# A change to a kernel

A Trainium2 kernel in raw Bass. Each change is traced through the code before it is run; then its result is given, and at the end why.

## The inputs

The reference program's inputs, by name, type and shape:

~~~text
x: float32 [12500, 256]
src: int32 [212500]
dst: int32 [212500]
edge_weight: float32 [212500]
L0_ffn_gamma: float32 [256]
L0_ffn_beta: float32 [256]
L0_ffn_Wr: float32 [256, 8]
L0_ffn_br: float32 [8]
L0_ffn_W1: float32 [8, 256, 512]
L0_ffn_b1: float32 [8, 512]
L0_ffn_W2: float32 [8, 512, 256]
L0_ffn_b2: float32 [8, 256]
~~~

## The kernel

This version passes the check below. Parts that the changes do not touch are left out, as marked.

~~~python
import numpy as np
import concourse.bass as bass
from concourse import mybir
from contextlib import ExitStack
F32 = mybir.dt.float32
F32R = mybir.dt.float32r
BF16 = mybir.dt.bfloat16
I32 = mybir.dt.int32
U32 = mybir.dt.uint32
ALU = mybir.AluOpType
ACT = mybir.ActivationFunctionType
AX = mybir.AxisListType
P = 128
N, D = 12500, 256
NEDGE = 212500
E, H = 8, 512
EPS = 1e-5
KD, KH = D // P, H // P
# ... lines 19 to 24 stand in the diff
ROUNDS = -(-EBLK * EROWS // PICK)
G = 7
TILES = -(-N // P)
GROUPS = TILES // G
PARTS = ((0, 4), (4, G))
PAIRS = [(s, min(s + 2, G)) for s in range(0, G, 2)]
NP = len(PAIRS)
LAST = N - (TILES - 1) * P
CAP = (TILES + 1) * P
# ... lines 34 to 40 left out
SB = 4
PIECES = E * KD
ZB = 4
def wait_from(engine, sem, value):
    if not isinstance(value, int) or value > 0:
        engine.wait_ge(sem, value)
def used(g, q):
    return NP * g + max(q - 1, 0)
def wait_apart(engine, sem, value, apart):
    engine.wait_ge(sem, value)
    engine.sem_inc(apart, 1)
# ... lines 52 to 55 left out
def experts(nc, engine, tile_expert, i):
    _, numbers = nc.values_load_multi_w_load_instructions(
        tile_expert[0:1, bass.ds(4 * i, 8)], engines=(engine.engine,), min_val=0, max_val=E - 1,
        skip_runtime_bounds_check_because="the table is cut off at the last expert")
    return numbers
class Steps:
    def __init__(self, engine, sem, start):
        self.engine, self.sem, self.start, self.n = engine, sem, start, 0
    def did(self, ins):
        ins.then_inc(self.sem, 1)
        self.n += 1
    def wait(self, apart=None):
        self.engine.wait_ge(self.sem, self.start + self.n)
        if apart is not None:
            self.engine.sem_inc(apart, 1)
    def then(self, ins):
        self.did(ins)
        self.wait()
def build(nc, x, src, dst, edge_weight, gamma, beta, Wr, br, W1, b1, W2, b2, out):
    ctx = ExitStack()
    with ctx:
        def sb(name, shape, dt):
            return ctx.enter_context(nc.sbuf_tensor(name, shape, dt))
        def sem(name):
            return ctx.enter_context(nc.semaphore(name))
        slots = nc.dram_tensor("slots", [SLOTS, ROW], F32, kind="Internal").ap()
        b1_dram = nc.dram_tensor("b1_dram", [E, H], F32, kind="Internal").ap()
        w1h = sb("w1h", [P, E, KD, H], F32R)
        w1l = sb("w1l", [P, E, KD, H], F32R)
        w2h = sb("w2h", [P, E, KH, D], F32R)
        w2l = sb("w2l", [P, E, KH, D], F32R)
        XG = G * D
        arena_x = sb("arena_x", [P, 3 * XG], F32)
# ... lines 89 to 92 left out
        stage = [arena_z[:, i * H:(i + 1) * H] for i in range(3)] + [stage_more[:, :]]
        scaled = [arena_z[:, 3 * H:4 * H], arena_x[:, 2 * XG + 4 * D:2 * XG + 4 * D + H]]
        betb = arena_z[:, 4 * H:4 * H + KD * P].rearrange("p (k m) -> p k m", k=KD)
        table_id = arena_x[:, XG:XG + KD * D].rearrange("p (k d) -> p k d", k=KD)
        newer = arena_x[:, XG + KD * D:XG + 2 * KD * D].bitcast(I32).rearrange("p (k d) -> p k d", k=KD)
        hot_s = [arena_x[:, XG + (4 + i) * D:XG + (5 + i) * D] for i in range(2)]
        later = [arena_x[:, XG + 6 * D + i * P:XG + 6 * D + (i + 1) * P] for i in range(2)]
        hot_d = [arena_x[:, 2 * XG + 2 * i * D:2 * XG + 2 * (i + 1) * D].rearrange("p (a d) -> p a d", a=2) for i in range(2)]
        ECT = EBLK * EROWS
        place_raw = arena_z[0:EROWS, 0:ECOLS].bitcast(I32)
        diag_key = arena_z[:, 5 * H:5 * H + PICK * P].rearrange("p (j n) -> p j n", j=PICK)
        zg = [arena_z[:, b * G * ROW:(b + 1) * G * ROW].rearrange("p (s d) -> p s d", s=G) for b in range(2)]
        arena_s = sb("arena_s", [P, 2 * ECT], F32)
        score = arena_s[:, 0:ECT]
# ... lines 107 to 109 left out
        diag_no = junk[:, 0:PICK * P].rearrange("p (j n) -> p j n", j=PICK)
# ... lines 111 to 122 left out
        table = sb("table", [P, KD, D], F32)
        ident = sb("ident", [P, P], F32)
        ones = sb("ones", [P, P], F32)
        onesb = sb("onesb", [P, P], BF16)
        before = sb("before", [P, P], BF16)
        iota_d = sb("iota_d", [P, D], F32)
# ... lines 129 to 136 left out
        brb = sb("brb", [P, E], F32)
        lbias = sb("lbias", [P, E], F32)
        bet_e = sb("bet_e", [P, KD, E, E], F32)
        b1row = sb("b1row", [E, H], F32)
        top = sb("top", [P, PICK], F32)
        pkey = sb("pkey", [P, PICK], F32)
        pw = sb("pw", [P, PICK], F32)
        valid = sb("valid", [P, PICK], F32)
        tkey = sb("tkey", [P, PICK], I32)
        trow = sb("trow", [P, PICK], I32)
        tblock = sb("tblock", [P, PICK], I32)
        number = sb("number", [P, PICK], F32)
        first_no = sb("first_no", [P, 1], F32)
        pki = sb("pki", [P, PICK], I32)
        psi = sb("psi", [P, PICK], I32)
        pdi = sb("pdi", [P, PICK], I32)
        psf = sb("psf", [P, PICK], F32)
        pdf = sb("pdf", [P, PICK], F32)
        wanted = sb("wanted", [P, PICK], U32)
        beaten = sb("beaten", [P, PICK], F32)
        alive = sb("alive", [P, PICK], F32)
# ... lines 158 to 172 left out
        which = sb("which", [P, 2, G], F32)
# ... lines 174 to 178 left out
        gap = sb("gap", [P, G], F32)
# ... lines 180 to 201 left out
        psum = ctx.enter_context(nc.psum_tensor("psum", [P, 8, 512], F32))
        bank = [psum[:, i, :] for i in range(8)]
        s_const = sem("s_const")
        dve_passed = sem("dve_passed")
# ... lines 206 to 212 left out
        edge_step = sem("edge_step")
# ... lines 214 to 216 left out
        wanted_ready = sem("wanted_ready")
        weights_in = sem("weights_in")
        diag_ready = sem("diag_ready")
        rows_ready = sem("rows_ready")
        hot_ready = sem("hot_ready")
        new_ready = sem("new_ready")
        merged = sem("merged")
        table_ready = sem("table_ready")
        stage_in = [sem(f"stage_in{i}") for i in range(SB)]
        w_high = sem("w_high")
        w_product = sem("w_product")
        w_scaled = sem("w_scaled")
        w_low = sem("w_low")
        w_read = sem("w_read")
        bias_added = sem("bias_added")
# ... lines 232 to 234 left out
        lbias_ready = sem("lbias_ready")
        wrg_ready = sem("wrg_ready")
        scratch_ready = sem("scratch_ready")
        x_in = [[sem(f"x_in{i}_{h}") for h in range(2)] for i in range(2)]
# ... lines 239 to 241 left out
        x_scale_ready = sem("x_scale_ready")
        z_scale_ready = sem("z_scale_ready")
        xn_ready = sem("xn_ready")
# ... lines 245 to 283 left out
        @block.sync
        def _(sp):
            for i, a in enumerate((src, dst)):
                sp.dma_start(raw[i].bitcast(a.dtype), a.rearrange("(p c) -> p c", p=EROWS)).then_inc(raw_in, 16)
            sp.dma_start(wr[:, :, :], Wr.rearrange("(k p) e -> p k e", p=P)).then_inc(small_in, 16)
            with nc.allow_non_contiguous_dma(reason="two values a partition"):
                sp.dma_start(gam[:, :], gamma.rearrange("(k p) -> p k", p=P)).then_inc(small_in, 16)
                sp.dma_start(bet[:, :], beta.rearrange("(k p) -> p k", p=P)).then_inc(small_in, 16)
# ... lines 292 to 320 stand in the diff
                    sp.dma_start(xg[b][:, lo:hi, :], x_tiled[:, bass.ds(g * G + lo, hi - lo), :]).then_inc(x_in[b][h], 16)
                else:
                    sp.dma_start(xg[b][:, lo:hi - 1, :], x_tiled[:, g * G + lo:g * G + hi - 1, :]).then_inc(x_in[b][h], 16)
                    sp.dma_start(xg[b][0:LAST, G - 1, :], x[(TILES - 1) * P:N, :]).then_inc(x_in[b][h], 16)
            def turn_over(g, b, load=True, full=True):
                for h, (lo, hi) in enumerate(PARTS):
                    sp.wait_ge(g_added, NP * g + (hi + 1) // 2)
# ... lines 328 to 338 stand in the diff
                for u in range(2):
                    turn_over(2 * i + u, u)
            turn_over(GROUPS - 4, 0)
            turn_over(GROUPS - 3, 1, full=False)
            turn_over(GROUPS - 2, 0, load=False)
            lo, hi = PARTS[1]
            sp.wait_ge(g_added, NP * GROUPS)
            sp.dma_start(out_tiled[:, (GROUPS - 1) * G:(GROUPS - 1) * G + lo, :], x1g[:, 0:lo, :]).then_inc(x1_out[0], 16)
            sp.dma_start(out_tiled[:, (GROUPS - 1) * G + lo:TILES - 1, :], x1g[:, lo:G - 1, :]).then_inc(x1_out[1], 16)
# ... lines 348 to 350 left out
            sp.dma_start(slots[E * CAP:SLOTS, :].rearrange("(n p) d -> p n d", p=P),
                         filler[:, :].unsqueeze(1).to_broadcast([P, SPARE, ROW])).then_inc(filled, 16)
            sp.wait_ge(tables_ready, 1)
            for e in range(E):
                r = sp.value_load(tail_i[0:1, e:e + 1], min_val=0, max_val=E * CAP)
                sp.dma_start(slots[bass.ds(r, P), :], filler[:, :]).then_inc(filled, 16)
# ... lines 357 to 363 left out
            def load_z(i, u):
                r = sp.value_load(tile_i[0:1, 1, bass.ds(4 * i + u, 1)], min_val=0, max_val=SLOTS - P)
                sp.dma_start(zin[u % ZB][:, :], slots[bass.ds(r, P), :]).then_inc(z_in[u % ZB], 16)
# ... lines 367 to 370 left out
            sp.dma_start(b1all, b1_dram.rearrange("(a e) h -> a e h", a=1).to_broadcast([P, E, H])).then_inc(bias_in, 16)
            sp.dma_start(b2all, b2.rearrange("(a e) d -> a e d", a=1).to_broadcast([P, E, D])).then_inc(bias_in, 16)
            with sp.Fori(1, NT // ZB) as i:
# ... lines 374 to 378 left out
        def _(pool):
            for i in range(EBLK):
                lo, hi = i * P, min((i + 1) * P, ECOLS)
                pool.iota(place_raw[:, lo:hi], pattern=[[0, hi - lo]], base=(ROW0 << 20) + (i << 16), channel_multiplier=1 << 20)
# ... lines 383 to 385 left out
            pool.memset(ident[:, :], 0.0).then_inc(s_const, 1)
            pool.memset(onesb[:, :], 1.0)
            pool.memset(before[:, :], 1.0).then_inc(s_const, 1)
            pool.wait_ge(s_const, 3)
            pool.affine_select(out=ident[:, :], in_=ident[:, :], compare_op=ALU.not_equal, fill=1.0,
                               base=0, pattern=[[-1, P]], channel_multiplier=1)
            pool.affine_select(out=before[:, :], in_=before[:, :], compare_op=ALU.is_gt, fill=0.0,
                               base=0, pattern=[[1, P]], channel_multiplier=-1)
            pool.memset(ones[:, :], 1.0)
            pool.memset(table[:, :, :], 0.0)
            pool.memset(bet_e[:, :, :, :], 0.0)
            pool.iota(first_no[:, :], pattern=[[0, 1]], base=1 - ROW0 * ECOLS, channel_multiplier=1, allow_small_or_imprecise_dtypes=True)
            pool.memset(score, 0.0).then_inc(score_zeroed, 1)
# ... lines 399 to 408 left out
            def low(ready, c, target, full, high):
                wait_apart(pool, ready, c, pool_passed)
                pool.tensor_tensor(target, full, high, ALU.subtract).then_inc(w_low, 1)
            pool.wait_ge(block_turned, EBLK)
            pool.memset(table_id[:, :, :], 0.0).then_inc(scratch_ready, 1)
            def fetch(r):
                wait_apart(pool, wanted_ready, r + 1, pool_passed)
                for j in range(PICK):
                    pool.indirect_dma_start(pw[:, j:j + 1], None, edge_weight.rearrange("(n a) -> n a", a=1),
                                            bass.IndirectOffsetOnAxis(ap=wanted[:, j:j + 1], axis=0)).then_inc(weights_in, 16)
            fetch(0)
            with pool.Fori(0, E) as e:
                for k in range(KD):
                    wait_apart(pool, w_high, 2 * e + k + 1, pool_passed)
# ... lines 423 to 430 left out
            most = pool.value_load(n_max[0:1, 0:1], min_val=0, max_val=ECT)
# ... lines 432 to 447 left out
            def scatter_add(i, u):
                b = u % 2
                wait_apart(pool, y_ready[b], 2 * i + u // 2 + 1, pool_passed)
                before = 32 * i + 16 * ((u + 1) // 2)
                if isinstance(i, int):
                    wait_from(pool, y_out[1 - b], before)
                else:
                    wait_apart(pool, y_out[1 - b], before, pool_passed)
                pool.indirect_dma_start(out[:, :], bass.IndirectOffsetOnAxis(ap=yid[u][:, 0:1], axis=0),
                                        ysb[b][:, :], None, compute_op=ALU.add).then_inc(y_out[b], 16)
# ... lines 458 to 468 left out
        def _(pe):
# ... lines 470 to 473 left out
            for i in range(EBLK):
                m = P if i < EBLK - 1 else ELAST
                nc.tensor.transpose(bank[i // 4][0:m, (i % 4) * P:(i % 4) * P + EROWS],
                                    key_raw[:, i * P:i * P + m], ident[0:EROWS, 0:EROWS]).then_inc(block_turned, 1)
            pe.wait_ge(block_out, 4)
            pe.wait_ge(n_edge_ready, 1)
            nc.tensor.transpose(bank[5][0:1, 0:P], n_edge[:, :], ident[:, :]).then_inc(n_edge_turned, 1)
# ... lines 481 to 484 left out
            def bias_product(e):
                for k in range(KD):
                    n = KD * e + k
                    pe.wait_ge(stage_in[n % SB], 16 * (n // SB) + 16)
                    nc.tensor.matmul(bank[7][0:E, :], bet_e[:, k, e, :], stage[n % SB], start=(n == 0), stop=(n == PIECES - 1)).then_inc(w_read, 1)
# ... lines 490 to 492 left out
            most = pe.value_load(n_max[0:1, 0:1], min_val=0, max_val=ECT)
            def picks(r, late=()):
                pe.wait_ge(diag_ready, r + 1)
# ... lines 496 to 498 left out
                last.then_inc(rows_ready, 1)
                for j in range(PICK):
                    if j < len(late):
                        bias_product(late[j])
                    pe.wait_ge(hot_ready, PICK * r + j + 1)
# ... lines 504 to 506 left out
                    last.then_inc(new_ready, 1)
# ... lines 508 to 517 left out
            def turn_x(g, q):
                pe.wait_ge(xn_ready, G * g + PAIRS[q][1])
                turn(PAIRS[q], xn, bank[q % 2]).then_inc(xT_mm, 1)
# ... lines 521 to 528 left out
            def turn_z(g, q, b):
                pe.wait_ge(z_ready, G * g + PAIRS[q][1])
                turn(PAIRS[q], zg[b], bank[4 + q % 2]).then_inc(zT_mm, 1)
# ... lines 532 to 544 left out
            def group(g, b, x_side=True, z_side=True, older=True):
                if x_side:
                    turn_x(g, 0)
                    turn_x(g, 1)
                    edge_product(g, 0)
                    turn_x(g, 2)
                    turn_x(g, 3)
                if older:
                    ranks(g - 2)
                if x_side:
                    edge_product(g, 1)
                if z_side:
                    turn_z(g - 1, 0, 1 - b)
                    turn_z(g - 1, 1, 1 - b)
                    logits(g - 1, 0)
                for q in range(2, NP):
                    if x_side:
                        edge_product(g, q)
                    if z_side:
                        turn_z(g - 1, q, 1 - b)
                        logits(g - 1, q - 1)
                if z_side:
                    logits(g - 1, NP - 1)
# ... lines 568 to 575 left out
            nc.tensor.matmul(bank[6][:, 0:E], onesb[:, :], earlier[:, :, G], start=True, stop=True).then_inc(count_mm, 1)
            pe.wait_ge(tables_ready, 1)
            pe.wait_ge(w_low, 2 * PIECES)
# ... lines 579 to 600 left out
            def down(i, u, e):
# ... lines 602 to 604 left out
                for k in range(KH):
                    for hs, ws in ((hh[b], w2h), (hh[b], w2l), (hl, w2h)):
                        last = nc.tensor.matmul(bank[6 + b][:, 0:D], hs[:, k * P:(k + 1) * P], ws[:, bass.ds(e, 1), k, :].rearrange("p a h -> p (a h)"),
                                                start=(k == 0 and ws is w2h and hs is not hl), stop=(k == KH - 1 and hs is hl))
# ... lines 609 to 625 left out
            with pe.Fori(1, NT // 4 - 1) as i:
# ... lines 627 to 633 left out
        def _(dve):
            v = nc.vector
            dve.wait_ge(raw_in, 32)
            t = Steps(dve, edge_step, 0)
            outer = junk[0:EROWS, 0:ECOLS]
            src_i, dst_i = raw[0].bitcast(I32), raw[1].bitcast(I32)
            t.did(v.tensor_tensor(outer, src_i, dst_i, ALU.max))
            t.then(v.scalar_tensor_tensor(out=src_i, in0=src_i, scalar=8, in1=dst_i, op0=ALU.logical_shift_left, op1=ALU.bitwise_or))
            dve.wait_ge(s_const, 1)
            t.then(v.tensor_tensor(src_i, src_i, place_raw, ALU.bitwise_or))
            v.scalar_tensor_tensor(out=key_raw, in0=outer, scalar=float(D), in1=key_raw, op0=ALU.is_lt, op1=ALU.mult).then_inc(keys_ready, 1)
# ... lines 645 to 648 left out
            for k in range(KD):
                v.tensor_scalar(wrg[:, k, :], wr[:, k, :], gam[:, k:k + 1], None, ALU.mult)
                v.tensor_copy(bet_e[:, k, :, :].rearrange("p a b -> p (a b)")[:, 0:E * E:E + 1], bet[:, k:k + 1].to_broadcast([P, E]))
                last = v.tensor_scalar(betb[:, k, :], ones[:, :], bet[:, k:k + 1], None, ALU.mult)
            last.then_inc(wrg_ready, 1)
            v.tensor_scalar(junk, score, 0.0, None, ALU.is_gt, ALU.add, accum_out=n_edge[:, :]).then_inc(n_edge_ready, 1)
            dve.wait_ge(n_edge_turned, 1)
            t.then(v.tensor_reduce(n_maxf[:, :], bank[5][0:1, 0:P], AX.X, ALU.max))
            v.tensor_copy(n_max[:, :], n_maxf[:, :]).then_inc(n_max_ready, 1)
# ... lines 658 to 730 stand in the diff
                return a.unsqueeze(2).to_broadcast([P, G, E])
            def rsqrt(t, a):
                u, w, r = var_u[:, a, :], rs_a[:, a, :], rs[:, a, :]
                t.wait()
                t.did(v.tensor_scalar(w.bitcast(I32), u.bitcast(I32), 1, None, ALU.arith_shift_right))
                yield
                t.wait()
                t.did(v.tensor_scalar(r.bitcast(I32), w.bitcast(I32), -1.0, float(0x5f3759df), ALU.mult, ALU.add))
                yield
                for _ in range(3):
                    t.wait()
                    t.did(v.tensor_tensor(w, r, r, ALU.mult))
                    yield
                    t.wait()
                    t.did(v.scalar_tensor_tensor(out=w, in0=w, scalar=-0.5, in1=u, op0=ALU.mult, op1=ALU.mult))
                    yield
                    t.wait()
                    t.did(v.scalar_tensor_tensor(out=r, in0=w, scalar=1.5, in1=r, op0=ALU.add, op1=ALU.mult))
                    yield
            def shifts(a, ready):
                v.scalar_tensor_tensor(out=shift[:, a, :], in0=mv[:, a, :, 0], scalar=-1.0, in1=rs[:, a, :], op0=ALU.mult, op1=ALU.mult).then_inc(ready, 1)
            def x_scales(g, b, loads=1, first=False):
                t = Steps(dve, x_step, X_STEPS * g)
                for s in range(G):
                    for h, (lo, hi) in enumerate(PARTS):
                        if s == lo:
                            dve.wait_ge(x_in[b][h], 8 * (g - b) + 16 * (loads if h == 1 else 1))
                    t.did(v.bn_stats(bn6[:, 1, s, :], xg[b][:, s, :]))
                    yield
                t.wait(apart=dve_passed)
                for s in range(G):
                    t.did(v.bn_aggr(mv[:, 1, s, :], bn6[:, 1, s, :]))
                    yield
                t.wait()
                t.did(v.tensor_scalar(var_u[:, 1, :], mv[:, 1, :, 1], 1.0, EPS, ALU.mult, ALU.add))
                yield
                if not first:
                    dve.wait_ge(xn_ready, G * g)
                for _ in rsqrt(t, 1):
                    yield
# ... lines 771 to 776 stand in the diff
                t.did(v.tensor_tensor(lg[:, :, :], bank[6][:, 0:G * E].rearrange("p (s e) -> p s e", s=G), over_tiles(lbias[:, :]), ALU.add))
                yield
                for k, l in ((0, lg), (1, lg2)):
                    t.wait()
                    t.did(v.tensor_reduce(best[:, k, :], l[:, :, :], AX.X, ALU.max))
                    yield
                    t.wait()
                    t.did(v.tensor_tensor(tmp8[:, :, :], l[:, :, :], over_experts(best[:, k, :]), ALU.is_equal))
                    yield
                    t.wait()
                    t.did(v.tensor_tensor(tmp8[:, :, :], tmp8[:, :, :], over_tiles(first_e[:, :]), ALU.mult))
                    yield
                    t.wait()
                    t.did(v.tensor_reduce(which[:, k, :], tmp8[:, :, :], AX.X, ALU.max))
                    yield
                    t.wait()
                    t.did(v.tensor_tensor(oh[:, k, :, :], over_tiles(first_e[:, :]), over_experts(which[:, k, :]), ALU.is_equal))
                    yield
                    if k == 0:
                        t.wait()
                        t.did(v.scalar_tensor_tensor(out=lg2[:, :, :], in0=oh[:, 0, :, :], scalar=-3.0e38, in1=lg[:, :, :], op0=ALU.mult, op1=ALU.add))
                        yield
                v.tensor_tensor(gap[:, :], best[:, 1, :], best[:, 0, :], ALU.subtract).then_inc(gap_ready, 1)
                t.wait()
                by_tile = chosen[:, :, 1:G + 1].rearrange("p e s -> p s e")
                t.did(v.tensor_tensor(by_tile, oh[:, 0, :, :], oh[:, 1, :, :], ALU.add))
                if not full:
                    t.did(v.tensor_scalar(rowok[:, :], rowok[:, :], float(LAST), None, ALU.is_lt))
                    t.wait()
                    t.did(v.tensor_scalar(chosen[:, :, G], chosen[:, :, G], rowok[:, :], None, ALU.mult))
                yield
                t.wait(apart=dve_passed)
                v.tensor_tensor_scan(out=earlier[:, :, :].rearrange("p e s -> p (e s)"), data0=running[:, :, :].rearrange("p e s -> p (e s)"),
                                     data1=chosen[:, :, :].rearrange("p e s -> p (e s)"), initial=0.0, op0=ALU.mult, op1=ALU.add).then_inc(chosen_ready, 1)
                yield
                t.did(v.tensor_copy(zg[b][:, :, D], tok[:, :]))
                t.did(v.tensor_scalar(zg[b][:, :, D + 1], which[:, 0, :], -1.0, float(E), ALU.mult, ALU.add))
                t.wait()
                t.did(v.tensor_scalar(tok[:, :], tok[:, :], float(G * P), None, ALU.add))
                assert t.n == ROUTE_STEPS or not full, t.n
                yield
            def place(g, b):
                t = Steps(dve, place_step, PLACE_STEPS * g)
                dve.wait_ge(rank_ready, g + 1)
                t.did(v.tensor_tensor(rank[:, :, :], bank[7][:, 0:G * E].rearrange("p (e s) -> p s e", e=E), over_tiles(base_e[:, :]), ALU.add))
                t.did(v.tensor_copy(chosen[:, :, 0], earlier[:, :, G]))
                dve.wait_ge(egap_ready, g + 1)
                t.did(v.tensor_scalar(esum[:, :], egap[:, :], 1.0, None, ALU.add))
                yield
                t.wait()
                t.did(v.reciprocal(wtop[:, :], esum[:, :]))
                t.did(v.tensor_tensor(tmp8b[:, :, :], oh[:, 0, :, :], rank[:, :, :], ALU.mult))
                yield
                t.wait()
                t.did(v.tensor_copy(zg[b][:, :, D + 2], wtop[:, :]))
                t.did(v.tensor_tensor(wsec[:, :], egap[:, :], wtop[:, :], ALU.mult))
                with nc.allow_low_precision(reason="summed in float32, whole numbers below 2^24"):
                    t.did(v.tensor_reduce(pos[b][:, 0, :], tmp8b[:, :, :], AX.X, ALU.add))
                yield
                t.wait()
                t.did(v.tensor_tensor(zg[b][:, :, D + 3], wsec[:, :], wtop[:, :], ALU.subtract))
                t.did(v.tensor_tensor(tmp8b[:, :, :], oh[:, 1, :, :], rank[:, :, :], ALU.mult))
                yield
                t.wait()
                with nc.allow_low_precision(reason="summed in float32, whole numbers below 2^24"):
                    v.tensor_reduce(pos[b][:, 1, :], tmp8b[:, :, :], AX.X, ALU.add).then_inc(routed, 1)
                assert t.n == PLACE_STEPS, t.n
            def group(g, b, first=False, last=False, loads=1):
                t = Steps(dve, stats_step, STATS_STEPS * g)
                scales = iter(()) if last else x_scales(g + 1, 1 - b, loads)
                router = iter(()) if first else route(g - 1, 1 - b)
                places = iter(()) if first or (isinstance(g, int) and g < 2) else place(g - 2, b)
                def fill(steps):
                    next(steps, None)
                if not first:
                    for _ in range(4):
                        fill(scales)
                for _ in places:
                    fill(scales)
                def add(q):
                    lo, hi = PAIRS[q]
                    if not first:
                        for h, part in enumerate(PARTS):
                            if lo == part[0]:
                                dve.wait_ge(x1_out[h], 16 * g)
                        dve.wait_ge(z_ready, G * (g - 1) + hi)
                    dve.wait_ge(g_ready, NP * g + q + 1)
                    v.tensor_tensor(x1g[:, lo:hi, :], bank[2 + q % 2][:, 0:(hi - lo) * D].rearrange("p (s d) -> p s d", d=D),
                                    xg[b][:, lo:hi, :], ALU.add).then_inc(g_added, 1)
                def stats(q):
                    dve.wait_ge(g_added, NP * g + q + 1)
                    for s in range(*PAIRS[q]):
                        t.did(v.bn_stats(bn6[:, 0, s, :], x1g[:, s, :]))
                        for _ in range(7 if q < 2 else 2):
                            fill(scales)
                add(0)
                add(1)
                for q in range(2, NP):
                    stats(q - 2)
                    add(q)
# ... lines 877 to 879 left out
                t.wait(apart=dve_passed)
# ... lines 881 to 884 left out
                t.wait()
                t.did(v.tensor_scalar(var_u[:, 0, :], mv[:, 0, :, 1], 1.0 + EPS, EPS * EPS, ALU.mult, ALU.add))
                fill(scales)
                fill(router)
                for _ in rsqrt(t, 0):
                    fill(scales)
                    fill(router)
                t.wait()
                shifts(0, z_scale_ready)
                for _ in scales:
                    pass
# ... lines 896 to 903 stand in the diff
                for u in range(2):
                    group(2 * i + u, u)
            group(GROUPS - 2, 0, loads=2)
            group(GROUPS - 1, 1, last=True)
            for _ in place(GROUPS - 2, 0):
                pass
            for _ in route(GROUPS - 1, 1, full=False):
                pass
            for _ in place(GROUPS - 1, 1):
                pass
            t = Steps(dve, count_step, 0)
            dve.wait_ge(count_mm, 1)
            t.then(v.tensor_copy(cnt[:, :], bank[6][:, 0:E]))
            t.did(v.tensor_tensor(tail_i[:, :], cnt[0:1, :], base_e[0:1, :], ALU.add))
            t.then(v.tensor_scalar(cnt_i[:, :], cnt[:, :], float(P - 1), None, ALU.add))
            t.then(v.tensor_scalar(tiles_i[:, :], cnt_i[:, :], 7, None, ALU.arith_shift_right))
            t.then(v.tensor_copy(tiles_f[:, :], tiles_i[:, :]))
            t.did(v.tensor_tensor_scan(out=ends[:, :], data0=ones[:, 0:E], data1=tiles_f[:, :], initial=0.0, op0=ALU.mult, op1=ALU.add))
            t.did(v.tensor_scalar(jump[:, :], tiles_f[:, :], float(-P), float(CAP), ALU.mult, ALU.add))
            t.then(v.tensor_scalar(tile_row[:, :], iota_d[:, 0:TABLE], float(P), None, ALU.mult))
            for e in range(E):
                t.did(v.scalar_tensor_tensor(out=tile_e[:, :], in0=iota_d[:, 0:TABLE], scalar=ends[:, e:e + 1], in1=tile_e[:, :], op0=ALU.is_ge, op1=ALU.add))
                t.then(v.tensor_scalar(tmp_t[:, :], iota_d[:, 0:TABLE], ends[:, e:e + 1], jump[:, e:e + 1], ALU.is_ge, ALU.mult))
                t.then(v.tensor_tensor(tile_row[:, :], tile_row[:, :], tmp_t[:, :], ALU.add))
            v.tensor_scalar(tile_i[:, 0, :], tile_e[0:1, :], float(E - 1), None, ALU.min)
            v.tensor_copy(tile_i[:, 1, :], tile_row[0:1, :]).then_inc(tables_ready, 1)
            def meta(i, u):
# ... lines 931 to 934 left out
                v.tensor_scalar(second[b][:, :], z[:, D + 1:D + 2], tile_e[:, bass.ds(j, 1)], None, ALU.not_equal).then_inc(meta_step, 1)
                dve.wait_ge(meta_step, j + 1)
                v.tensor_copy(yid[b][:, :], z[:, D:D + 1])
                v.scalar_tensor_tensor(out=ywt[b][:, :], in0=second[b][:, :], scalar=z[:, D + 3:D + 4], in1=z[:, D + 2:D + 3],
                                       op0=ALU.mult, op1=ALU.add).then_inc(meta_ready, 1)
            def x_low(i, u):
                b = u % 2
                dve.wait_ge(xh_ready, 4 * i + u + 1)
                v.tensor_tensor(xl[b][:, :], bank[b][:, 0:D], xh[b][:, :].bitcast(F32), ALU.subtract).then_inc(xl_ready, 1)
            def h_low(i, u):
# ... lines 945 to 947 left out
                v.tensor_tensor(hl[:, :], bank[4 + b][:, :], hh[b][:, :].bitcast(F32), ALU.subtract).then_inc(hl_ready, 1)
            def h_bias(i, u, e):
# ... lines 950 to 952 left out
                v.tensor_tensor(hact[b], bank[2 + b], b1all[:, bass.ds(e, 1), :].rearrange("p a h -> p (a h)"), ALU.add).then_inc(h_added, 1)
            def y_bias(i, u, e):
# ... lines 955 to 957 left out
                v.tensor_tensor(ysum[b], bank[6 + b][:, 0:D], b2all[:, bass.ds(e, 1), :].rearrange("p a d -> p (a d)"), ALU.add).then_inc(y_added, 1)
# ... lines 959 to 978 left out
            with dve.Fori(1, NT // 4 - 1) as i:
# ... lines 980 to 986 left out
        def _(act):
            def copy(out_, in_):
                return nc.scalar.activation(out_, in_, ACT.Copy)
            act.wait_ge(s_const, 4)
            act.wait_ge(score_zeroed, 1)
            tv = score.rearrange("p (b r) -> p b r", b=EBLK)
            for q in range(4):
                hi = min(4 * q + 4, EBLK)
                act.wait_ge(block_turned, hi)
                full = hi - 4 * q - (1 if q == 3 else 0)
                bv = bank[q].rearrange("p (b r) -> p b r", b=4)
                ins = copy(tv[:, 4 * q:4 * q + full, :], bv[:, 0:full, 0:EROWS])
                if q == 3:
                    ins = copy(tv[0:ELAST, EBLK - 1, :], bv[0:ELAST, full, 0:EROWS])
                ins.then_inc(block_out, 1)
            act.wait_ge(small_in, 80)
            def high1(i, b):
                e, k = 2 * i + b // 2, b % 2
                act.wait_ge(stage_in[b], 16 * i + 16)
                nc.scalar.activation(w1h[:, bass.ds(e, 1), k, :].rearrange("p a h -> p (a h)"), stage[b], ACT.Copy,
                                     scale=gam[:, k:k + 1]).then_inc(w_high, 1)
                wait_from(act, w_low, SB * i + b - 1)
                nc.scalar.activation(scaled[k], stage[b], ACT.Copy, scale=gam[:, k:k + 1]).then_inc(w_product, 1)
            for b in range(SB):
                high1(0, b)
# ... lines 1012 to 1022 stand in the diff
                                     bias=shift[:, 1, s:s + 1]).then_inc(xn_ready, 1)
            def z_norm(g, s, b):
                nc.scalar.activation(zg[b][:, s, 0:D], x1g[:, s, :], ACT.Identity, scale=rs[:, 0, s:s + 1],
                                     bias=shift[:, 0, s:s + 1]).then_inc(z_ready, 1)
            def width(q):
                return (PAIRS[q][1] - PAIRS[q][0]) * D
            def x_copy(g, q):
                act.wait_ge(xT_mm, NP * g + q + 1)
                wait_from(act, g_ready, used(g, q))
                copy(xT[q % 2][:, 0:width(q)], bank[q % 2][:, 0:width(q)]).then_inc(xT_ready, 1)
            def z_copy(g, q):
                act.wait_ge(zT_mm, NP * g + q + 1)
                wait_from(act, logits_ready, used(g, q))
                copy(zT[q % 2][:, 0:width(q)], bank[4 + q % 2][:, 0:width(q)]).then_inc(zT_ready, 1)
            def exp_gap(g):
                act.wait_ge(gap_ready, g + 1)
                nc.scalar.activation(egap[:, :], gap[:, :], ACT.Exp).then_inc(egap_ready, 1)
            def group(g, b, x_side=True, z_side=True, older=True):
                if x_side:
                    act.wait_ge(x_scale_ready, g + 1)
                    for s in range(3):
                        x_norm(g, s, b)
                    x_copy(g, 0)
                    x_norm(g, 3, b)
                    x_norm(g, 4, b)
                    x_copy(g, 1)
                    x_norm(g, 5, b)
                    x_norm(g, 6, b)
                    x_copy(g, 2)
                if older:
                    exp_gap(g - 2)
                if z_side:
                    act.wait_ge(z_scale_ready, g)
                    wait_from(act, sent[1 - b], 16 * G * (g - 1 - (1 - b)))
                    for s in range(4):
                        z_norm(g - 1, s, 1 - b)
                    z_copy(g - 1, 0)
                if x_side:
                    x_copy(g, 3)
                if z_side:
                    z_norm(g - 1, 4, 1 - b)
                    z_norm(g - 1, 5, 1 - b)
                    z_copy(g - 1, 1)
# ... lines 1066 to 1073 stand in the diff
            with act.Fori(2, GROUPS // 2) as i:
                for u in range(2):
                    group(2 * i + u, u)
            group(GROUPS, 0, x_side=False)
            exp_gap(GROUPS - 1)
            def x_high(i, u):
                j, b = 4 * i + u, u % 2
                act.wait_ge(zx_mm, j + 1)
                wait_from(act, h_mm, j - 1)
                copy(xh[b][:, :], bank[b][:, 0:D]).then_inc(xh_ready, 1)
# ... lines 1084 to 1087 left out
            def h_high(i, u):
# ... lines 1089 to 1091 left out
                copy(hh[b][:, :], bank[4 + b][:, :]).then_inc(hh_ready, 1)
# ... lines 1093 to 1115 left out
            with act.Fori(1, NT // 4 - 1) as i:
# ... lines 1117 to 1136 left out
~~~

## The check

Each version is built for the chip and then run in the instruction-level simulator with its race detector on. The run must end, and the outputs must be finite and agree with the reference within bounds. A version can fail by a data race, a semaphore race, a deadlock, NaN or inf, wrong values, a read of memory that it has not written, or a refusal by the build. The simulator fills memory that was never written with NaN and refuses most reads of bytes that still belong to an earlier tile. The race detector takes semaphore waits and drains, with what follows from them, as order. Queue order serves between TensorE's matmuls and transposes, except in the row-tile case below; on another engine it does not order a compute instruction's write after an earlier compute instruction's read, whatever the distance. It also counts as data races, when nothing orders them, two engines on one PSUM bank and 32-partition quadrant, reads included; two matmuls from different row tiles of one tiling mode into one bank and quadrant; and two Pool instructions in which different Q7 cores both read or both write the same 16 partitions, the cores being counted from each operand's start partition. A wait on an engine's compute instruction covers its earlier compute instructions. Most reads of SBUF or PSUM bytes last written under another tensor's name are refused, padding included.

## Change 1, to the kernel above

~~~diff
--- before.py
+++ after.py
@@ -19,6 +19,7 @@
 EROWS, ECOLS = 125, NEDGE // 125
 EBLK = -(-ECOLS // P)
 ELAST = ECOLS - (EBLK - 1) * P
+HALF = 2
 EARLY = 1
 ROW0 = 9
 PICK = 8
@@ -292,29 +293,6 @@
             sp.dma_start(brb[:, :], br.rearrange("(a e) -> a e", a=1).to_broadcast([P, E])).then_inc(small_in, 16)
             sp.dma_start(b1row[:, :], b1).then_inc(small_in, 16)
             sp.wait_ge(block_turned, EBLK)
-            w1_pieces = W1.rearrange("(i u) (k p) h -> i u k p h", u=2, p=P)
-            w2_pieces = W2.rearrange("(i u) (k p) d -> i u k p d", u=2, p=P)
-            def load_w1(i, b):
-                before = SB * i + b + 1 - SB
-                wait_from(sp, w_read, before)
-                wait_from(sp, w_product, before)
-                sp.dma_start(stage[b], w1_pieces[bass.ds(i, 1), b // 2, b % 2, :, :].rearrange("a p h -> p (a h)")).then_inc(stage_in[b], 16)
-            for b in range(SB):
-                load_w1(0, b)
-            with sp.Fori(1, E // 2) as i:
-                for b in range(SB):
-                    load_w1(i, b)
-            def load_w2(i, b):
-                sp.dma_start(stage[b].rearrange("p (k d) -> p k d", k=2),
-                             w2_pieces[bass.ds(i, 1), b // 2, 2 * (b % 2):2 * (b % 2) + 2, :, :].rearrange("a k p d -> p (a k) d")).then_inc(stage_in[b], 16)
-            for b in range(SB):
-                sp.wait_ge(w_read, PIECES - SB + b + 1)
-                sp.wait_ge(w_product, PIECES - SB + b + 1)
-                load_w2(0, b)
-            with sp.Fori(1, E // 2) as i:
-                for b in range(SB):
-                    sp.wait_ge(w_low, PIECES + SB * (i - 1) + b + 1)
-                    load_w2(i, b)
             def load_x(g, b, h, full=True):
                 lo, hi = PARTS[h]
                 if full or h == 0:
@@ -328,11 +306,37 @@
                     sp.dma_start(out_tiled[:, bass.ds(g * G + lo, hi - lo), :], x1g[:, lo:hi, :]).then_inc(x1_out[h], 16)
                     if load:
                         load_x(g + 2, b, h, full)
+            w1_pieces = W1.rearrange("(i u) (k p) h -> i u k p h", u=2, p=P)
+            w2_pieces = W2.rearrange("(i u) (k p) d -> i u k p d", u=2, p=P)
+            def load_w1(i, b):
+                before = SB * i + b + 1 - SB
+                wait_from(sp, w_read, before)
+                wait_from(sp, w_product, before)
+                sp.dma_start(stage[b], w1_pieces[bass.ds(i, 1), b // 2, b % 2, :, :].rearrange("a p h -> p (a h)")).then_inc(stage_in[b], 16)
+            for b in range(SB):
+                load_w1(0, b)
             for h in range(2):
                 load_x(0, 0, h)
+            with sp.Fori(1, E // 2) as i:
+                for b in range(SB):
+                    load_w1(i, b)
+            def load_w2(i, b):
+                sp.dma_start(stage[b].rearrange("p (k d) -> p k d", k=2),
+                             w2_pieces[bass.ds(i, 1), b // 2, 2 * (b % 2):2 * (b % 2) + 2, :, :].rearrange("a k p d -> p (a k) d")).then_inc(stage_in[b], 16)
+            for b in range(SB):
+                sp.wait_ge(w_read, PIECES - SB + b + 1)
+                sp.wait_ge(w_product, PIECES - SB + b + 1)
+                load_w2(0, b)
+            def more_w2(lo, hi):
+                with sp.Fori(lo, hi) as i:
+                    for b in range(SB):
+                        sp.wait_ge(w_low, PIECES + SB * (i - 1) + b + 1)
+                        load_w2(i, b)
+            more_w2(1, HALF)
             sp.wait_ge(table_ready, 1)
             for h in range(2):
                 load_x(1, 1, h)
+            more_w2(HALF, E // 2)
             sp.wait_ge(bias_added, 1)
             sp.dma_start(b1_dram, b1row[:, :]).then_inc(bias_out, 16)
             with sp.Fori(0, GROUPS // 2 - 2) as i:
@@ -658,73 +662,6 @@
             dve.wait_ge(n_max_ready, 1)
             most = dve.value_load(n_max[0:1, 0:1], min_val=0, max_val=ECT)
             edge_before = t.n
-            def over_columns(a):
-                return a.unsqueeze(2).to_broadcast([P, PICK, P])
-            def pick_round(r, start):
-                t = Steps(dve, edge_step, start)
-                t.then(v.max(top[:, :], score))
-                word = top[:, :].bitcast(I32)
-                t.did(v.tensor_scalar(tkey[:, :], word, D * D - 1, None, ALU.bitwise_and))
-                t.did(v.tensor_scalar(trow[:, :], word, 20, None, ALU.logical_shift_right))
-                t.did(v.tensor_scalar(tblock[:, :], word, 9, 15 * P, ALU.logical_shift_right, ALU.bitwise_and))
-                t.did(v.tensor_scalar(valid[:, :], top[:, :], 0.0, None, ALU.is_gt))
-                t.wait()
-                t.did(v.scalar_tensor_tensor(out=pkey[:, :], in0=tkey[:, :], scalar=1.0, in1=valid[:, :], op0=ALU.add, op1=ALU.mult))
-                t.then(v.scalar_tensor_tensor(out=number[:, :], in0=trow[:, :], scalar=float(ECOLS), in1=tblock[:, :], op0=ALU.mult, op1=ALU.add))
-                t.then(v.scalar_tensor_tensor(out=number[:, :], in0=number[:, :], scalar=first_no[:, :], in1=valid[:, :], op0=ALU.add, op1=ALU.mult))
-                v.tensor_scalar(wanted[:, :], number[:, :], 1.0, 0.0, ALU.subtract, ALU.max).then_inc(wanted_ready, 1)
-                t.wait(apart=dve_passed)
-                t.did(v.tensor_tensor(diag_key, ident[:, :].unsqueeze(1).to_broadcast([P, PICK, P]), over_columns(pkey[:, :]), ALU.mult))
-                v.tensor_tensor(diag_no, ident[:, :].unsqueeze(1).to_broadcast([P, PICK, P]), over_columns(number[:, :]), ALU.mult).then_inc(diag_ready, 1)
-                t.did(v.match_replace(out=score, in_to_replace=top[:, :], in_values=score, imm_value=0.0))
-                t.did(v.tensor_scalar(pki[:, :], pkey[:, :], 1.0, None, ALU.subtract))
-                t.wait()
-                t.did(v.tensor_scalar(psi[:, :], pki[:, :], 8, None, ALU.arith_shift_right))
-                t.did(v.tensor_scalar(pdi[:, :], pki[:, :], D - 1, None, ALU.bitwise_and))
-                t.wait()
-                t.did(v.tensor_copy(psf[:, :], psi[:, :]))
-                t.did(v.tensor_copy(pdf[:, :], pdi[:, :]))
-                dve.wait_ge(rows_ready, r + 1)
-                for j in range(PICK + 1):
-                    if j < PICK:
-                        t.did(v.tensor_scalar(later[j % 2], bank[2 + j // 4][:, (j % 4) * P:(j % 4 + 1) * P], number[:, j:j + 1], None, ALU.is_gt))
-                    if j > 0:
-                        a = j - 1
-                        t.wait()
-                        t.did(v.scalar_tensor_tensor(out=later[a % 2], in0=bank[a // 4][:, (a % 4) * P:(a % 4 + 1) * P], scalar=pkey[:, a:a + 1],
-                                                     in1=later[a % 2], op0=ALU.is_equal, op1=ALU.mult, accum_out=beaten[:, a:a + 1]))
-                        if j < PICK:
-                            t.wait()
-                t.wait()
-                t.did(v.tensor_scalar(alive[:, :], beaten[:, :], 0.0, None, ALU.is_equal))
-                t.wait()
-                dve.wait_ge(weights_in, 16 * PICK * r + 16 * PICK)
-                def hot(j):
-                    v.tensor_scalar(hot_s[j % 2], iota_d[:, :], psf[:, j:j + 1], alive[:, j:j + 1], ALU.is_equal, ALU.mult)
-                    v.tensor_scalar(hot_d[j % 2][:, 0, :], iota_d[:, :], pdf[:, j:j + 1], pw[:, j:j + 1], ALU.is_equal, ALU.mult)
-                    v.tensor_scalar(hot_d[j % 2][:, 1, :], iota_d[:, :], pdf[:, j:j + 1], number[:, j:j + 1], ALU.is_equal, ALU.mult).then_inc(hot_ready, 1)
-                hot(0)
-                hot(1)
-                for j in range(PICK):
-                    b = 4 * (1 - j % 2)
-                    t.wait(apart=dve_passed)
-                    dve.wait_ge(new_ready, PICK * r + j + 1)
-                    t.did(v.tensor_tensor(newer[:, :, :], psum[:, b:b + KD, D:2 * D], table_id[:, :, :], ALU.is_gt))
-                    t.did(v.tensor_tensor(table_id[:, :, :], psum[:, b:b + KD, D:2 * D], table_id[:, :, :], ALU.max))
-                    t.wait(apart=dve_passed)
-                    t.did(v.copy_predicated(table[:, :, :], newer[:, :, :], psum[:, b:b + KD, 0:D]))
-                    if j + 2 < PICK:
-                        hot(j + 2)
-                return t.n
-            per_round = pick_round(0, edge_before)
-            with dve.If(most > PICK):
-                with dve.Fori(1, ROUNDS) as r:
-                    with dve.If(most > PICK * r):
-                        pick_round(r, edge_before + per_round * r)
-            v.memset(gap[:, :], 0.0).then_inc(table_ready, 1)
-            v.tensor_tensor(lbias[:, :], bank[6][:, 0:E], brb[:, :], ALU.add).then_inc(lbias_ready, 1)
-            dve.wait_ge(w_read, PIECES)
-            v.tensor_tensor(b1row[:, :], bank[7][0:E, :], b1row[:, :], ALU.add).then_inc(bias_added, 1)
             def over_tiles(a):
                 return a.unsqueeze(1).to_broadcast([P, G, E])
             def over_experts(a):
@@ -771,6 +708,77 @@
                 t.wait()
                 shifts(1, x_scale_ready)
                 assert t.n == X_STEPS, t.n
+            def over_columns(a):
+                return a.unsqueeze(2).to_broadcast([P, PICK, P])
+            def pick_round(r, start, spare=iter(())):
+                t = Steps(dve, edge_step, start)
+                t.then(v.max(top[:, :], score))
+                word = top[:, :].bitcast(I32)
+                t.did(v.tensor_scalar(tkey[:, :], word, D * D - 1, None, ALU.bitwise_and))
+                t.did(v.tensor_scalar(trow[:, :], word, 20, None, ALU.logical_shift_right))
+                t.did(v.tensor_scalar(tblock[:, :], word, 9, 15 * P, ALU.logical_shift_right, ALU.bitwise_and))
+                t.did(v.tensor_scalar(valid[:, :], top[:, :], 0.0, None, ALU.is_gt))
+                t.wait()
+                t.did(v.scalar_tensor_tensor(out=pkey[:, :], in0=tkey[:, :], scalar=1.0, in1=valid[:, :], op0=ALU.add, op1=ALU.mult))
+                t.then(v.scalar_tensor_tensor(out=number[:, :], in0=trow[:, :], scalar=float(ECOLS), in1=tblock[:, :], op0=ALU.mult, op1=ALU.add))
+                t.then(v.scalar_tensor_tensor(out=number[:, :], in0=number[:, :], scalar=first_no[:, :], in1=valid[:, :], op0=ALU.add, op1=ALU.mult))
+                v.tensor_scalar(wanted[:, :], number[:, :], 1.0, 0.0, ALU.subtract, ALU.max).then_inc(wanted_ready, 1)
+                t.wait(apart=dve_passed)
+                t.did(v.tensor_tensor(diag_key, ident[:, :].unsqueeze(1).to_broadcast([P, PICK, P]), over_columns(pkey[:, :]), ALU.mult))
+                v.tensor_tensor(diag_no, ident[:, :].unsqueeze(1).to_broadcast([P, PICK, P]), over_columns(number[:, :]), ALU.mult).then_inc(diag_ready, 1)
+                t.did(v.match_replace(out=score, in_to_replace=top[:, :], in_values=score, imm_value=0.0))
+                t.did(v.tensor_scalar(pki[:, :], pkey[:, :], 1.0, None, ALU.subtract))
+                t.wait()
+                t.did(v.tensor_scalar(psi[:, :], pki[:, :], 8, None, ALU.arith_shift_right))
+                t.did(v.tensor_scalar(pdi[:, :], pki[:, :], D - 1, None, ALU.bitwise_and))
+                t.wait()
+                t.did(v.tensor_copy(psf[:, :], psi[:, :]))
+                t.did(v.tensor_copy(pdf[:, :], pdi[:, :]))
+                for _ in range(G):
+                    next(spare, None)
+                dve.wait_ge(rows_ready, r + 1)
+                for j in range(PICK + 1):
+                    if j < PICK:
+                        t.did(v.tensor_scalar(later[j % 2], bank[2 + j // 4][:, (j % 4) * P:(j % 4 + 1) * P], number[:, j:j + 1], None, ALU.is_gt))
+                    if j > 0:
+                        a = j - 1
+                        t.wait()
+                        t.did(v.scalar_tensor_tensor(out=later[a % 2], in0=bank[a // 4][:, (a % 4) * P:(a % 4 + 1) * P], scalar=pkey[:, a:a + 1],
+                                                     in1=later[a % 2], op0=ALU.is_equal, op1=ALU.mult, accum_out=beaten[:, a:a + 1]))
+                        if j < PICK:
+                            t.wait()
+                t.wait()
+                t.did(v.tensor_scalar(alive[:, :], beaten[:, :], 0.0, None, ALU.is_equal))
+                t.wait()
+                dve.wait_ge(weights_in, 16 * PICK * r + 16 * PICK)
+                def hot(j):
+                    v.tensor_scalar(hot_s[j % 2], iota_d[:, :], psf[:, j:j + 1], alive[:, j:j + 1], ALU.is_equal, ALU.mult)
+                    v.tensor_scalar(hot_d[j % 2][:, 0, :], iota_d[:, :], pdf[:, j:j + 1], pw[:, j:j + 1], ALU.is_equal, ALU.mult)
+                    v.tensor_scalar(hot_d[j % 2][:, 1, :], iota_d[:, :], pdf[:, j:j + 1], number[:, j:j + 1], ALU.is_equal, ALU.mult).then_inc(hot_ready, 1)
+                hot(0)
+                hot(1)
+                for _ in spare:
+                    pass
+                for j in range(PICK):
+                    b = 4 * (1 - j % 2)
+                    t.wait(apart=dve_passed)
+                    dve.wait_ge(new_ready, PICK * r + j + 1)
+                    t.did(v.tensor_tensor(newer[:, :, :], psum[:, b:b + KD, D:2 * D], table_id[:, :, :], ALU.is_gt))
+                    t.did(v.tensor_tensor(table_id[:, :, :], psum[:, b:b + KD, D:2 * D], table_id[:, :, :], ALU.max))
+                    t.wait(apart=dve_passed)
+                    t.did(v.copy_predicated(table[:, :, :], newer[:, :, :], psum[:, b:b + KD, 0:D]))
+                    if j + 2 < PICK:
+                        hot(j + 2)
+                return t.n
+            per_round = pick_round(0, edge_before, x_scales(0, 0, first=True))
+            with dve.If(most > PICK):
+                with dve.Fori(1, ROUNDS) as r:
+                    with dve.If(most > PICK * r):
+                        pick_round(r, edge_before + per_round * r)
+            v.memset(gap[:, :], 0.0).then_inc(table_ready, 1)
+            v.tensor_tensor(lbias[:, :], bank[6][:, 0:E], brb[:, :], ALU.add).then_inc(lbias_ready, 1)
+            dve.wait_ge(w_read, PIECES)
+            v.tensor_tensor(b1row[:, :], bank[7][0:E, :], b1row[:, :], ALU.add).then_inc(bias_added, 1)
             def route(g, b, full=True):
                 t = Steps(dve, route_step, ROUTE_STEPS * g)
                 dve.wait_ge(logits_ready, NP * g + NP)
@@ -896,8 +904,6 @@
                 for _ in router:
                     pass
                 assert t.n == STATS_STEPS, t.n
-            for _ in x_scales(0, 0, first=True):
-                pass
             group(0, 0, first=True)
             group(1, 1)
             with dve.Fori(1, GROUPS // 2 - 1) as i:
@@ -1012,11 +1018,13 @@
             with act.Fori(1, E // 2) as i:
                 for b in range(SB):
                     high1(i, b)
-            with act.Fori(0, E // 2) as i:
-                for b in range(SB):
-                    e, k = 2 * i + b // 2, b % 2
-                    act.wait_ge(stage_in[b], 16 * i + 16 * (PIECES // SB) + 16)
-                    copy(w2h[:, bass.ds(e, 1), 2 * k:2 * k + 2, :].rearrange("p a k d -> p (a k d)"), stage[b]).then_inc(w_high, 1)
+            def high2(lo, hi):
+                with act.Fori(lo, hi) as i:
+                    for b in range(SB):
+                        e, k = 2 * i + b // 2, b % 2
+                        act.wait_ge(stage_in[b], 16 * i + 16 * (PIECES // SB) + 16)
+                        copy(w2h[:, bass.ds(e, 1), 2 * k:2 * k + 2, :].rearrange("p a k d -> p (a k d)"), stage[b]).then_inc(w_high, 1)
+            high2(0, HALF)
             def x_norm(g, s, b):
                 wait_from(act, xT_mm, NP * (g - 1) + s // 2 + 1)
                 nc.scalar.activation(xn[:, s, :], xg[b][:, s, :], ACT.Identity, scale=rs[:, 1, s:s + 1],
@@ -1066,8 +1074,11 @@
                     z_norm(g - 1, 6, 1 - b)
                     z_copy(g - 1, 2)
                     z_copy(g - 1, 3)
+            act.wait_ge(table_ready, 1)
+            act.wait_ge(w_low, PIECES)
+            group(0, 0, z_side=False, older=False)
+            high2(HALF, E // 2)
             act.wait_ge(w_low, 2 * PIECES)
-            group(0, 0, z_side=False, older=False)
             group(1, 1, older=False)
             group(2, 0)
             group(3, 1)
~~~

### Trace

1. Hunks, in order.
 - `HALF = 2`: a new constant.
 - SP: W1/W2 loading moves below `load_x` and `turn_over`. `load_x(0, 0, h)` goes after the first four W1 loads. The W2 loop is split by `more_w2(1, HALF)` and `more_w2(HALF, E // 2)` around the wait on `table_ready` and `load_x(1, 1, h)`. Touches `xg`, `stage`, `x_in`, `stage_in`.
 - DVE: `pick_round` moves below `x_scales` and gains `spare`. Round 0 gets `x_scales(0, 0, first=True)`. The call before `group(0, 0, first=True)` goes. Touches `bn6`, `mv`, `var_u`, `rs_a`, `rs`, `shift`, `x_step`, `x_scale_ready`.
 - ACT: W2 copying becomes `high2(0, HALF)` and `high2(HALF, E // 2)`. `group(0, 0, ...)` sits between, behind waits on `table_ready` and `w_low >= PIECES`. Touches `xn`, `xT`, `w2h`, `w_high`.

2. Names and builder. `x_scales`, `rsqrt` and `shifts` are defined before the call to `pick_round`; `over_columns` needs nothing above it. The default `spare=iter(())` is shared but always empty, so the traced loop body for r >= 1 adds nothing. `per_round` comes from `t.n` of `pick_round` alone, because `x_scales` has its own `Steps` on `x_step`. The dynamic rounds therefore start at unchanged `edge_step` values. The assert on `X_STEPS` sees the same steps as before.

3. Does the early `load_x(0, 0, h)` overwrite live bytes? The definition of `xg` is left out; the printed scratch slices of `arena_x` begin at XG = 1792: `table_id`, `newer`, `hot_s`, `later`, then `hot_d` and `scaled[1]` from 2*XG. This fits `xg[0]` at 0:XG. If `raw` or `key_raw` lay there, SP has already passed `sp.wait_ge(block_turned, EBLK)`. The last transpose follows `keys_ready`, which covers the DVE's reads of both raw arrays. Closed as far as printed lines reach.

4. Round 0 on DVE. The first `for _ in range(G)` takes seven `bn_stats`. At s = 0 and s = 4 it waits for `x_in[0][h]` at 8*(0-0)+16 = 16. SP issues these two DMAs after four W1 loads whose `wait_from` values are -3, -2, -1, 0, so nothing on SP waits for DVE here. The rest runs after `hot(1)`: `t.wait(apart=dve_passed)` covers the `bn_stats`, and every dependent step has its own `t.wait()`. `first=True` skips the wait on `xn_ready`. Shift i reads `rs` after a `t.wait()`.

5. Write after read on DVE: `x_scales(1, 1)` later writes `mv[:, 1]`, read by `shifts(1, ...)`, which is not counted in `t`. Its `bn_aggr` waits for seven later `bn_stats`, and a wait on an engine's compute instruction covers its earlier compute instructions, `shifts` included. `bn6` was read by counted `bn_aggr` steps already waited on. `rs` and `shift` are read by ACT; `dve.wait_ge(xn_ready, G * g)` with g = 1 asks for 7 and closes that.

6. `x_scale_ready` now reaches 1 before the table is finished. Could ACT start group 0 too soon, and PE write banks 0 to 3 while DVE reads `psum[:, b:b + KD, ...]`? ACT has `act.wait_ge(table_ready, 1)`. The increment is on `v.memset(gap...)`, after the last `copy_predicated`, so it covers all those bank reads. PE's `turn_x(0, 0)` into bank 0 waits for `xn_ready` from ACT. DVE may still read bank 6 for `lbias` and bank 7 for `b1row`; group 0 uses banks 0 to 3. The Trainium skill's PSUM page makes a collision a matter of bank and quadrant, so separate banks do not meet. Logits need `zT_ready`, which comes from ACT's group 1.

7. Group 0 now runs while W2 is being split. Its `xn` writes may land on `scaled[1]` at 2*XG+1024..1536. Pool reads `scaled` for the W1 low parts only. `act.wait_ge(w_low, PIECES)` orders all 16 of those reads before `x_norm`, hence before PE, `g_ready` and DVE's `add(0)`. W1's ACT writes of `scaled` precede those Pool reads.

8. `stage[0..2]` lies in `arena_z`, shared with `zg[0]` and `zg[1]`. Does anything write `zg` early? `z_norm(0, ...)` is in ACT's `group(1, 1, older=False)`, behind `act.wait_ge(w_low, 2 * PIECES)`. DVE's `route(0, 0)` waits for `logits_ready`, downstream of that. PIECES = 16, so the value is 32 and every stage read has ended.

9. W2 loops by hand. SP's `load_w2(0, b)` fills pieces 0..3 after W1 reads. `more_w2(1, 2)`: i = 1 waits for `w_low` 17..20 and fills pieces 4..7. ACT's `high2(0, 2)` waits for `stage_in[b]` at 80 and 96, supplying Pool for both trips. `more_w2(2, 4)` waits for 21..24 and 25..28. `high2(2, 4)` waits for 112 and 128. Each stage reload in `more_w2` still follows its piece's low subtraction, and indices cover 0..3 once.

10. Is there a cycle? ACT's second half needs `table_ready`. Round 0 needs `weights_in`, whose `fetch(0)` stands before Pool's weight loops. Its PE bias products need W1 loads, which precede any table wait on SP, and ACT's `high1` precedes its table wait. ACT's group 0 needs PE and DVE; DVE's `x_scales(1, 1)` needs `load_x(1, 1, h)`, issued after `table_ready` and before `more_w2(HALF, ...)`. `x_copy(0, 3)` needs `g_ready` 2, from `edge_product(0, 1)`; products 2 and 3 are fed by DVE's adds. DVE's preceding wait is `w_read` at 16, for W1 only. So group 0 finishes and the rest of W2 flows.

11. Later rounds: the Pool lines 423 to 430 and 432 to 447 are left out. If all W2 subtractions come before the later `fetch(r)`, then a run with `most > PICK` would leave Pool waiting for `w_high` from `high2(HALF, ...)`, ACT for `table_ready`, DVE for `weights_in`. That branch needs more than 8 edges with both ends below 256 in one partition. With 212500 edges over 12500 nodes, uniform ends give about 212500*(256/12500)^2 = 89 in all, under one per partition. With such inputs the branch is not taken; it remains a risk for skewed ones.

12. Semaphores: `table_ready` has one increment; `w_low` and `w_high` each keep one incrementing engine. The second `x_in[0]` increment follows `g_added`, which DVE raises after its first wait. `stage_in` reloads in `more_w2` stay behind `w_low`, the others behind `w_read` and `w_product`. No new ambiguous wait appears.

13. Weighing: no certain fault on printed lines. The riskiest new access is group 0 over `arena_x` during W2 work, closed by `act.wait_ge(table_ready, 1)` and `act.wait_ge(w_low, PIECES)`. Residual risks are the Pool order with several rounds and unseen aliases. The forecast is that the version will pass.

Verdict before the run: it passes the check (chance of passing: 80 in 100).

### Result

The version passed the check.

## Why change 1 passed

A near version failed with a data race:

~~~text
RaceCondition: Single-core race (core 0)
WRITE(arena_x) without proper synchronization with prior op READ(arena_x) which is PE instruction #51, but this WRITE is only synchronized with PE instructions through #49.
Prior Instruction I-1163 :  PE Matmult out=[dt.float32@psum_set+2560:[[4096, 128], [1, 512]]] in=[dt.float32@arena_x_set+3584:[[5376, 128], [1, 512]], dt.float32@arena_x_set+2944:[[5376, 128], [1, 128]]] start_tensor_calc=True stop_tensor_calc=True tile_size=(128, 128) tile_position=(0, 0)  update:S[new_ready]++1
[cut]
~~~

From that version to this one:

~~~diff
--- before.py
+++ after.py
@@ -1075,4 +1075,5 @@
                     z_copy(g - 1, 2)
                     z_copy(g - 1, 3)
+            act.wait_ge(table_ready, 1)
             act.wait_ge(w_low, PIECES)
             group(0, 0, z_side=False, older=False)
~~~

The risky place is the start of ACT's `group(0, 0, z_side=False, older=False)`. In the kernel before the change, `x_scales(0, 0, first=True)` ran after every edge round, so `x_scale_ready` itself told ACT that the rounds were over. Now it is raised inside round 0, before that round's waits on `new_ready`, while PE may still be reading `hot_s` and `hot_d`.

The near version lacked only `act.wait_ge(table_ready, 1)`. Its message names a PE matmul that increments `new_ready` and reads `arena_x` at 3584, which is 2*XG, the start of `hot_d[0]`, and at 2944, the second half of `hot_s[0]` (2816 to 3071). The write was ordered only through PE instruction #49, not #51. The writer is cut from the message. Likely it is `x_norm` writing `xn`, if `xn` takes the third part of `arena_x`; its placement is left out. DVE's own later writes follow all its `new_ready` waits.

The added line closes this: `table_ready` is raised by `v.memset(gap[:, :], 0.0)`, after DVE has waited for `new_ready` of every pick. `act.wait_ge(w_low, PIECES)` does not give that order. The deciding rule, semaphore order between a PE read and another engine's overwrite, comes from the check as stated and the message; the skill's overview likewise calls unsynchronized access a real hazard.

On a chip. No chip run of this version is shown, and a pass in the simulator leaves that open.

The trace in hindsight. The forecast was right. Step 6 decided it by finding that `x_scale_ready` comes early and that `table_ready` holds ACT back, but it followed only PSUM banks. Step 7 looked at `arena_x` only through `scaled[1]`; the near version's message shows a PE matmul that reads `hot_d[0]` and `hot_s[0]`, at least one of which the unordered write overlaps (only `hot_d[0]` if the writer stays in the third part of `arena_x`). Step 13 named `arena_x` and the right wait, without those reads.

Steps 3, 7 and 11 rest on left-out lines: the place of `xg`, Pool's reads of `scaled`, and Pool's order of W2 work and later rounds. The pass settles the first two for this check. Step 11's cycle with `most > PICK` stays open if the test inputs never take that branch; not run on skewed inputs as far as shown.

To carry over. When a ready signal is raised earlier to overlap two phases, list what its old position implied, including another engine's reads of scratch that shares an arena, and check that the consumer now waits for a signal raised after those reads.
